# Tanh-gated windowed cross-attention and quantised feed-forward block with residuals

A Trainium2 kernel in raw Bass, and a series of changes to it. Each change is traced through the code, then its result is given.

The kernel normalises x, attends from each query to a window of KW = 4 context positions, adds the gated result to `xres`, normalises again, and runs a quantised GELU feed-forward. Here NB = 4, TB = 8, NT = 32, NP = 16, D = 256 and FC = 8; attention is software-pipelined over 16 pairs of 128-row tiles. In `step(i, k)` each engine works on pairs of different lag: TensorE projects queries and attention outputs and gathers K and V, VectorE makes scores and softmax, ScalarE evacuates PSUM and takes exponentials, and GpSimd weighs V and computes inverse deviations. Most work buffers exist twice and are picked by the pair's parity. Counting semaphores order the engines against each other and also most dependent instructions of one engine.

## The inputs

The reference program's inputs, by name, type and shape:

~~~text
x: float32 [4, 1024, 256]
ctx_1024: float32 [4, 77, 256]
itok_BxS_0_511: int32 [4, 1024]
g_xattn: float32 [1]
g_ffn: float32 [1]
L0_xattn_Wq: float32 [256, 256]
L0_xattn_Wkv: float32 [512, 256]
L0_xattn_Wo: float32 [256, 256]
L0_ffn_W_in: float32 [256, 1024]
L0_ffn_b_in: float32 [1024]
L0_ffn_W_out: float32 [1024, 256]
L0_ffn_b_out: float32 [256]
~~~

## The kernel

This version passes the check below. Parts that the changes do not touch are left out, as marked.

~~~python
from contextlib import ExitStack
import concourse.bass as bass
from concourse import mybir
P = 128
ALU = mybir.AluOpType
ACT = mybir.ActivationFunctionType
AX = mybir.AxisListType
F32 = mybir.dt.float32
F16 = mybir.dt.float16
BF16 = mybir.dt.bfloat16
I16 = mybir.dt.int16
I32 = mybir.dt.int32
LN_EPS = 1e-5
AMAX_FLOOR = 1e-8
W_LEVELS = 127.0
A_LEVELS = 32767.0
NEG = -3.4028234663852886e38
POW2_BITS = 0x7F800000
HALF_TOP = 16384.0
def flamingo_kernel(nc, x, ctx_kv, seg, g_xattn, g_ffn, w_q, w_kv, w_o, w_in, b_in, w_out, b_out, out):
    NB, LQ, D = x.shape
    LKV = ctx_kv.shape[1]
    F = w_in.shape[1]
    H, HD = 16, D // 16
    KW = 4
    U = LKV + KW - 1
    C = D // P
    FC = F // P
    TB = LQ // P
    NT = NB * TB
    NP = NT // 2
    NG = NT // 4
    GT = 4 * P
    SCALE = float(HD) ** -0.5
    with ExitStack() as ctx:
        def sem(name):
            return ctx.enter_context(nc.semaphore(name))
# ... lines 38 to 40 left out
            def __init__(self, start, length):
                self.at, self.end = start, start + length
            def put(self, name, shape, dt):
                n = size[dt]
                for d in shape[1:]:
                    n *= d
                off = (self.at + 31) // 32 * 32
                self.at = off + n
                assert self.at <= self.end, (name, self.at - self.end)
                return nc.alloc_sbuf_tensor_at(name, shape, dt, offset=off)
        HID = FC * GT * 4 * NG
        SLOT = HID // NG
        XN2T = C * NT * P * 4
        RES = NT * D * 4
        KEEP = 13824
# ... lines 56 to 85 left out
        xmax = keep_r.put("xmax", [P, NP], F32)
        consts = keep_r.put("consts", [P, 16], F32)
        ones = keep_r.put("ones", [P, P], F32)
        diag = keep_r.put("diag", [P, P], F32)
        onehot = a_r.put("onehot", [U, KW, NT * P], BF16)
        kvtab = a_r.put("kvtab", [U, NB, 2, 2 * D], F16)
        wqT = a_r.put("wqT", [P, C, D], F32)
        woT = a_r.put("woT", [P, C, D], F32)
        def pair(name, shape, dt=F32):
            return [a_r.put(f"{name}{i}", shape, dt) for i in range(2)]
        xT, q = pair("xT", [P, C, 2 * P]), pair("q", [P, 2, D])
        prod, vsel = pair("prod", [P, KW, D]), pair("vsel", [P, KW, D])
        o, oT, xn2 = pair("o", [P, 2, D]), pair("oT", [P, C, 2 * P]), pair("xn2", [P, 2, D])
        s, e, pr = pair("s", [P, 2, KW, H]), pair("e", [P, 2, KW, H]), pair("pr", [P, 2, KW, H])
        smax, ssum, srec = pair("smax", [P, 2, H]), pair("ssum", [P, 2, H]), pair("srec", [P, 2, H])
        bn1 = a_r.put("bn1", [P, TB, 6], F32)
        mv1, ve1, rstd1 = a_r.put("mv1", [P, NT, 2], F32), a_r.put("ve1", [P, NT], F32), a_r.put("rstd1", [P, NT], F32)
        bn2 = pair("bn2_", [P, 2, 6])
        mv, ve, rstd, nbias = pair("mv", [P, 2, 2]), pair("ve", [P, 2]), pair("rstd", [P, 2]), pair("nbias", [P, 2])
        wq_mean = a_r.put("wq_mean", [P, C], F32)
        ctxT = a_r.put("ctxT", [P, C, NB * U], F32)
        wkvT = pre2_r.put("wkvT", [P, C, 2 * D], F32)
        seg_i = pre_r.put("seg_i", [U, NB * LQ], I32)
        seg_b = pre_r.put("seg_b", [U, NB * LQ], BF16)
        wkv_ld = pre_r.put("wkv_ld", [P, 2 * C, D], F32)
        ctx_ld = pre_r.put("ctx_ld", [U, NB, D], F32)
        wq_ld = pre2_r.put("wq_ld", [P, C, D], F32)
        wo_ld = pre2_r.put("wo_ld", [P, C, D], F32)
        win_ld = pre2_r.put("win_ld", [P, C, F], F32)
        wout_ld = pre2_r.put("wout_ld", [P, FC, D], F32)
        w_i16 = pre2_r.put("w_i16", [P, FC, D], I16)
        win_f16 = pre2_r.put("win_f16", [P, FC, D], F16)
        seg_t = keep_r.put("seg_t", [P, NT], I32)
        seg_f = keep_r.put("seg_f", [P, NT], F32)
        jo = keep_r.put("jo", [U, KW], F32)
        kvp = keep_r.put("kvp", [U, 4, NB], F32)
# ... lines 122 to 129 left out
        bank01 = ctx.enter_context(nc.psum_tensor("bank01", [P, 1024], F32))
        bank23 = ctx.enter_context(nc.psum_tensor("bank23", [P, 1024], F32))
        bank45 = ctx.enter_context(nc.psum_tensor("bank45", [P, 1024], F32))
        bank67 = ctx.enter_context(nc.psum_tensor("bank67", [P, 1024], F32))
# ... lines 134 to 136 left out
        ps_o, ps_y = bank67[:, 0:512], bank67[:, 512:1024]
        s_x = [sem(f"x_loaded{b}") for b in range(NB)]
        s_ctx, s_wkv, s_segb, s_segt = sem("ctx_loaded"), sem("wkv_loaded"), [sem(f"segb_loaded{b}") for b in range(NB)], sem("segt_loaded")
        s_wq, s_wo, s_win, s_wout = sem("wq_loaded"), sem("wo_loaded"), sem("win_loaded"), sem("wout_loaded")
        s_small, s_gate = sem("bin_loaded"), sem("gates_bout_loaded")
        s_ident0, s_ident, s_jo = sem("ident_zeroed"), sem("ident_ready"), sem("jo_ready")
        s_const = sem("consts_ready")
        s_winsc = sem("win_scales_ready")
        s_hhia = sem("hidden_hi_ready_scalar")
        s_ctxTp, s_ctxT, s_wkvTp, s_wkvT = sem("ctxT_in_psum"), sem("ctxT_ready"), sem("wkvT_in_psum"), sem("wkvT_ready")
        s_wqTp, s_wqT, s_woTp, s_woT = sem("wqT_in_psum"), sem("wqT_ready"), sem("woT_in_psum"), sem("woT_ready")
        s_kv, s_kvscale, s_kvhi, s_kvlo = sem("kv_in_psum"), sem("kv_scales"), sem("kv_hi_ready"), sem("kv_lo_ready")
        s_oh, s_neg = sem("onehot_ready"), sem("neg_ready")
        s_winTp, s_winq, s_w8p, s_w8 = sem("winT_in_psum"), sem("win_quantised"), sem("win8_in_psum"), sem("win8_ready")
        s_wout8, s_rel = sem("wout8_ready"), sem("wout_row_ratio")
        s_tanh = sem("tanh_ready")
        s_vc = sem("vector_setup_chain")
        s_bn1, s_mv1, s_ve1, s_rstd1 = sem("stats1_parts"), sem("mean_var1_ready"), sem("var1_eps_ready"), sem("rstd1_ready")
        s_bn2 = sem("stats2_parts")
        s_mv, s_ve, s_rstd, s_nb = sem("mean_var_ready"), sem("var_eps_ready"), sem("rstd_ready"), sem("norm_bias_ready")
        s_wqc = sem("wq_centred")
        s_xTp, s_xT = sem("xT_in_psum"), sem("xT_ready")
        s_qp, s_q = sem("q_in_psum"), sem("q_ready")
        s_kp, s_prod, s_red = sem("k_in_psum"), sem("qk_products"), sem("scores_summed")
        s_masked, s_smax, s_shift = sem("scores_masked"), sem("score_max"), sem("scores_shifted")
        s_exp, s_ssum, s_srec, s_p = sem("exp_ready"), sem("exp_sum"), sem("exp_sum_inv"), sem("probs_ready")
        s_vp, s_vc2 = sem("v_in_psum"), sem("v_copied")
        s_pv, s_pv2, s_o = sem("pv_products"), sem("pv_halves"), sem("o_tile_ready")
        s_oTp, s_oT, s_yp, s_x1 = sem("oT_in_psum"), sem("oT_ready"), sem("attn_out_in_psum"), sem("x1_ready")
        s_xn2, s_xn2Tp, s_xn2T = sem("xn2_ready"), sem("xn2T_in_psum"), sem("xn2T_ready")
        s_xmax = sem("xn2_max")
        s_pace = [sem("pace_vector"), sem("pace_scalar")]
        s_xall, s_qxr, s_qxs = sem("x_amax_diagonal"), sem("x_amax_in_psum"), sem("x_scale_ready")
        s_bias = sem("bout_scaled")
# ... lines 171 to 185 left out
        ON_ACT = (3, FC - 1)
        BIN_AT = NB * U
        def by_dve(f):
            return f - sum(a < f for a in ON_ACT)
        def first(u, n):
            return not isinstance(u, int) or u >= n
        block = ctx.enter_context(nc.Block())
        @block.sync
        def _(sp):
            sp.dma_start(ctx_ld[0:LKV, :, :], ctx_kv.rearrange("b j d -> j b d")).then_inc(s_ctx, 16)
            sp.dma_start(wkv_ld[:], w_kv.rearrange("(c p) d -> p c d", p=P)).then_inc(s_wkv, 16)
            sp.dma_start(xres[:, 0:TB, :], x_d[0]).then_inc(s_x[0], 16)
            sp.dma_start(wo_ld[:], w_o.rearrange("(c p) d -> p c d", p=P)).then_inc(s_wo, 16)
            sp.dma_start(win_ld[:], w_in.rearrange("(c p) f -> p c f", p=P)).then_inc(s_win, 16)
            for b in range(1, NB):
                sp.dma_start(seg_i[:, b * LQ:(b + 1) * LQ], seg[b].partition_broadcast(U)).then_inc(s_segb[b], 16)
            for b in range(1, NB):
                sp.dma_start(xres[:, TB * b:TB * (b + 1), :], x_d[b]).then_inc(s_x[b], 16)
            sp.dma_start(wout_ld[:], w_out.rearrange("(c p) d -> p c d", p=P)).then_inc(s_wout, 16)
            for g in range(NG - 1):
                b, t0 = g * 4 // TB, g * 4 % TB
                sp.wait_ge(s_x1b, g + 1)
                sp.dma_start(out_d[b, :, t0:t0 + 4, :], xres[:, 4 * g:4 * g + 4, :]).then_inc(s_base, 16)
            sp.wait_ge(s_out, 1)
            sp.dma_start(out_d[NB - 1, :, TB - 4:TB - 2, :], y[(NG - 1) % 2][:, 0:2, :]).then_inc(s_last[0], 16)
            sp.wait_ge(s_base, 16 * (NG - 1))
            for k in range(2):
                sp.wait_ge(s_stored[k], 16 * ((NG - k) // 2))
                sp.wait_ge(s_last[k], 16)
        @block.gpsimd
        def _(pool):
            pool.memset(ident[:], 0.0).then_inc(s_ident0, 1)
            pool.memset(ident16[:], 0.0).then_inc(s_ident0, 1)
            pool.memset(ones[:], 1.0).then_inc(s_const, 1)
            pool.memset(consts[:, 0:TB], LN_EPS).then_inc(s_const, 1)
            pool.memset(consts[:, TB:2 * TB], -0.5).then_inc(s_const, 1)
            pool.wait_ge(s_ident0, 2)
            for m in (ident, ident16):
                pool.affine_select(out=m[:], in_=m[:], compare_op=ALU.not_equal, fill=1.0, base=0,
                                   pattern=[[-1, P]], channel_multiplier=1).then_inc(s_ident, 1)
            pool.iota(jo[:], pattern=[[1, KW]], base=0, channel_multiplier=1,
                      allow_small_or_imprecise_dtypes=True).then_inc(s_jo, 1)
            def inv_std1(b):
                at = slice(b * TB, (b + 1) * TB)
                pool.wait_ge(s_mv1, b + 1)
                pool.tensor_tensor(ve1[:, at], mv1[:, at, 1], consts[:, 0:TB], ALU.add).then_inc(s_ve1, 1)
                pool.wait_ge(s_ve1, b + 1)
                pool.tensor_tensor(rstd1[:, at], ve1[:, at], consts[:, TB:2 * TB], ALU.pow).then_inc(s_rstd1, 1)
            def inv_std2(u, k):
                pool.wait_ge(s_mv, u + 1)
                if u >= 2:
                    pool.wait_ge(s_nb, u - 1)
                    pool.wait_ge(s_xn2, u - 1)
                pool.tensor_tensor(ve[k][:], mv[k][:, :, 1], consts[:, 0:2], ALU.add).then_inc(s_ve, 1)
                pool.wait_ge(s_ve, u + 1)
                pool.tensor_tensor(rstd[k][:], ve[k][:], consts[:, TB:TB + 2], ALU.pow).then_inc(s_rstd, 1)
            def weigh_v(u, k, t):
                n = 2 * u + t
                v3 = vsel[t][:].rearrange("p o (h d) -> p (o h) d", h=H)
                pool.wait_ge(s_vc2, n + 1)
                pool.wait_ge(s_p, u + 1)
                pool.tensor_tensor(v3, v3, pr[k][:, t].rearrange("p o h -> p (o h)").unsqueeze(2).broadcast_to([P, KW * H, HD]),
                                   ALU.mult).then_inc(s_pv, 1)
                pool.wait_ge(s_pv, n + 1)
                pool.tensor_tensor(vsel[t][:, 0:2, :], vsel[t][:, 0:2, :], vsel[t][:, 2:4, :], ALU.add).then_inc(s_pv2, 1)
                pool.wait_ge(s_pv2, n + 1)
                if first(u, 2):
                    pool.wait_ge(s_oTp, u - 1)
                pool.tensor_tensor(o[k][:, t, :], vsel[t][:, 0, :], vsel[t][:, 1, :], ALU.add).then_inc(s_o, 1)
            def step(i, k):
                if 4 <= i < NP + 4:
                    inv_std2(i - 4, k)
                if 2 <= i < NP + 2:
                    weigh_v(i - 2, k, 0)
                    if i < NP + 1:
                        weigh_v(i - 2, k, 1)
            pool.wait_ge(s_const, 3)
            inv_std1(0)
            for i in range(NP + 4):
                if 4 <= i <= NB + 2:
                    inv_std1(i - 3)
                step(i, i % 2)
            pool.wait_ge(s_bias, 1)
            for g in range(NG):
                v = xres[:, 4 * g:4 * g + 4, :]
                pool.wait_ge(s_xq, min(g + 3, NG + 1))
                pool.tensor_tensor(v, v, bout[:].unsqueeze(1).broadcast_to([P, 4, D]), ALU.add).then_inc(s_x1b, 1)
            pool.wait_ge(s_base, 16 * (NG - 1))
            for g in range(NG - 1):
                b, t0 = g * 4 // TB, g * 4 % TB
                pool.wait_ge(s_ys, 4 * g + 4)
                pool.dma_start(out_d[b, :, t0:t0 + 4, :], y[g % 2][:], accum_op=ALU.add).then_inc(s_stored[g % 2], 16)
        @block.scalar
        def _(act):
            act.dma_start(ctx_ld[LKV:U, :, :], ctx_kv[:, LKV - 1, :].partition_broadcast(U - LKV)).then_inc(s_ctx, 16)
            act.dma_start(bin_ld[:], b_in.rearrange("(c p) -> c p", p=P)).then_inc(s_small, 16)
            act.dma_start(wq_ld[:], w_q.rearrange("(c p) d -> p c d", p=P)).then_inc(s_wq, 16)
            act.dma_start(seg_i[:, 0:LQ], seg[0].partition_broadcast(U)).then_inc(s_segb[0], 16)
            act.dma_start(seg_t[:].rearrange("p (b t) -> p b t", b=NB), seg.rearrange("b (p t) -> p b t", p=P)).then_inc(s_segt, 16)
            act.dma_start(gates[:, 0:1], g_xattn.partition_broadcast(P)).then_inc(s_gate, 16)
            act.dma_start(gates[:, 1:2], g_ffn.partition_broadcast(P)).then_inc(s_gate, 16)
            act.dma_start(bout[:], b_out.partition_broadcast(P)).then_inc(s_gate, 16)
            def copy(dst, src):
                return act.activation(dst, src, ACT.Copy)
            def hold(i):
                if not isinstance(i, int):
                    act.sem_inc(s_pace[1], 1)
            act.wait_ge(s_ctxTp, 1)
            copy(ctxT[:], bank67[:].rearrange("p (c n) -> p c n", c=C)[:, :, 0:NB * U]).then_inc(s_ctxT, 1)
            copy(bin_[:], bank67[:, BIN_AT:BIN_AT + FC]).then_inc(s_ctxT, 1)
            act.wait_ge(s_wqTp, 1)
            copy(wqT[:].rearrange("p c d -> p (c d)"), ps_o).then_inc(s_wqT, 1)
            def kv_high(b):
                act.wait_ge(s_kvscale, b // 2 + 1)
                t, c0 = kv_ap[b]
                act.activation(kvtab[:, b, 0, :], t[0:U, c0:c0 + 2 * D], ACT.Copy, scale=kvp[:, 2, b:b + 1]).then_inc(s_kvhi, 1)
            def round_win(hf):
                act.wait_ge(s_winsc, hf + 1)
                for f in range(hf * FC // 2, (hf + 1) * FC // 2):
                    at = f % (FC // 2) * D
                    ins = act.activation(w_i16[:, f, :], wide[hf][:, at:at + D], ACT.Copy, scale=sc_win[:, f:f + 1])
                ins.then_inc(s_winq, 1)
                act.wait_ge(s_winq, 2 * hf + 1)
                fs = slice(hf * FC // 2, (hf + 1) * FC // 2)
                copy(win_f16[:, fs, :], w_i16[:, fs, :]).then_inc(s_winq, 1)
            def norm2(u, k):
# ... lines 312 to 315 left out
                for t in range(2 if u < NP - 1 else 1):
                    ins = act.activation(xn2[k][:, t, :], xres[:, 2 * u + t, :], ACT.Identity,
                                         bias=nbias[k][:, t:t + 1], scale=rstd[k][:, t:t + 1])
                ins.then_inc(s_xn2, 1)
            def evac_oT(u, k):
                act.wait_ge(s_oTp, u + 1)
                if first(u, 2):
                    act.wait_ge(s_yp, u - 1)
                copy(oT[k][:].rearrange("p c n -> p (c n)"), ps_o).then_inc(s_oT, 1)
            def copy_v(u, t):
                n = 2 * u + t
                act.wait_ge(s_vp, n + 1)
                if first(n, 2):
                    act.wait_ge(s_o, n - 1)
                copy(vsel[t][:].rearrange("p o d -> p (o d)"), ps_v[:]).then_inc(s_vc2, 1)
            def exp(u, k):
                act.wait_ge(s_shift, u + 1)
                act.activation(e[k][:].rearrange("p t o h -> p (t o h)"), s[k][:].rearrange("p t o h -> p (t o h)"),
                               ACT.Exp, scale=SCALE).then_inc(s_exp, 1)
            def evac_xn2T(u, k):
                act.wait_ge(s_xn2Tp, u + 1)
                hold(u)
                copy(xn2T[:, u // 2, :, k * 2 * P:(k + 1) * 2 * P], ps_t.rearrange("p (c n) -> p c n", c=C)).then_inc(s_xn2T, 1)
            def evac_xT(u, k):
                act.wait_ge(s_xTp, u + 1)
                if first(u, 2):
                    act.wait_ge(s_qp, u - 1)
                copy(xT[k][:].rearrange("p c n -> p (c n)"), ps_t).then_inc(s_xT, 1)
            def evac_q(u, k):
                act.wait_ge(s_qp, u + 1)
                if first(u, 2):
                    act.wait_ge(s_prod, 2 * u - 2)
                act.wait_ge(s_rstd1, u // (TB // 2) + 1)
                for t in range(2):
                    ins = act.activation(q[k][:, t, :], ps_q[:, t * D:(t + 1) * D], ACT.Copy,
                                         scale=rstd1[:, 2 * u + t:2 * u + t + 1])
                ins.then_inc(s_q, 1)
            def keep_win8(hf):
                act.wait_ge(s_w8p, hf + 1)
                copy(win8[:, :, hf * F // 2:(hf + 1) * F // 2],
                     bank67[:, hf * 512:(hf + 1) * 512].bitcast(F16).rearrange("p (c f) -> p c f", c=C)).then_inc(s_w8, 1)
            def step(i, k):
                on = lambda lag: lag <= i < NP + lag
                if i == NP + 1:
                    copy_v(i - 2, 0)
                if on(2):
                    exp(i - 2, k)
                if on(2) and i < NP + 1:
                    copy_v(i - 2, 0)
                if on(5):
                    evac_xn2T(i - 5, 1 - k)
                if on(3):
                    evac_oT(i - 3, 1 - k)
                if on(2) and i < NP + 1:
                    copy_v(i - 2, 1)
                if on(0):
                    evac_xT(i, k)
                if on(4):
                    norm2(i - 4, k)
                if on(0):
                    evac_q(i, k)
            evac_xT(0, 0)
            act.wait_ge(s_woTp, 1)
            copy(woT[:].rearrange("p c d -> p (c d)"), ps_y).then_inc(s_woT, 1)
            kv_high(0)
            kv_high(1)
            evac_q(0, 0)
            act.wait_ge(s_gate, 48)
            act.activation(tanhs[:], gates[:], ACT.Tanh).then_inc(s_tanh, 1)
            step(1, 1)
            kv_high(2)
            kv_high(3)
            for i in range(2, NP + 2):
                step(i, i % 2)
            evac_oT(NP - 1, 1)
            evac_xn2T(NP - 3, 1)
            norm2(NP - 2, 0)
            round_win(0)
            norm2(NP - 1, 1)
            evac_xn2T(NP - 2, 0)
            keep_win8(0)
            evac_xn2T(NP - 1, 1)
            round_win(1)
            keep_win8(1)
            act.wait_ge(s_qxs, 1)
            act.activation(qx[:, 6:7], consts[:, 0:1], ACT.Gelu)
            def gelu(g, k):
                for f in range(FC):
                    act.wait_ge(s_z, g * FC + f + 1)
                    hold(g)
                    bank = wide[f // 2 % 4][:, (f % 2) * 512:(f % 2) * 512 + GT]
                    act.activation(hidden[:, g, f, :], bank, ACT.Gelu, bias=bin_[:, f:f + 1],
                                   scale=zscale[:, f:f + 1]).then_inc(s_h, 1)
            with act.Fori(0, NG) as g:
                gelu(g, 0)
            act.wait_ge(s_qhs, 2)
            act.wait_ge(s_rel, 1)
            def round_h(g, k):
                for m in range(FC // 2):
# ... lines 415 to 419 left out
                    act.activation(hq[m][:, c0:2, :], hidden[:, g, 2 * m + c0:2 * m + 2, :], ACT.Copy,
                                   scale=qh[:, 3:4]).then_inc(s_hq, 1)
                    f = 2 * m + 1
                    if f in ON_ACT:
# ... lines 424 to 429 left out
                        act.activation(hhi[f][:], hq[m][:, 1, :], ACT.Copy,
                                       scale=rel_wout[:, f:f + 1]).then_inc(s_hhia, 1)
            def scale_out(g, k):
                if first(g, 2):
                    act.wait_ge(s_stored[k], 8 * g - 8 * k)
                for t in range(4):
                    act.wait_ge(s_acc, g * 4 + t + 1)
                    bank = wide[2 * k + t // 2][:, (t % 2) * 512:(t % 2) * 512 + D]
                    act.activation(y[k][:, t, :], bank, ACT.Copy, scale=qh[:, 5:6]).then_inc(s_ys, 1)
            act.activation(hq[0][:, 0, :], hidden[:, 0, 0, :], ACT.Copy, scale=qh[:, 3:4]).then_inc(s_hq0, 1)
            round_h(0, 0)
            for g in range(1, 4):
# ... lines 442 to 447 left out
            act.wait_ge(s_out, 2)
            act.dma_start(out_d[NB - 1, :, TB - 2:TB, :], y[(NG - 1) % 2][:, 2:4, :]).then_inc(s_last[1], 16)
        @block.tensor
        def _(pe):
# ... lines 452 to 465 left out
            def weight_T(dst, ld, landed, n, done):
                pe.wait_ge(landed, n)
                for r in range(C):
                    for c in range(C):
                        mm = pe.transpose(dst[:, c * D + r * P:c * D + (r + 1) * P], ld[:, r, c * P:(c + 1) * P], ident[:])
                mm.then_inc(done, 1)
            pe.wait_ge(s_ctxT, 2)
            pe.wait_ge(s_wkvT, 1)
            def project_kv(b):
                t, c0 = kv_ap[b]
                for c in range(C):
                    mm = pe.matmul(t[0:U, c0:c0 + 2 * D], ctxT[:, c, b * U:(b + 1) * U], wkvT[:, c, :],
                                   start=(c == 0), stop=(c == C - 1))
                mm.then_inc(s_kv, 1)
# ... lines 480 to 503 left out
            def gather_k(u, t):
                n = 2 * u + t
                if first(n, 1):
                    pe.wait_ge(s_prod, n)
                gather(ps_k, 0, u, t, s_kp)
            def gather_v(u, t):
                n = 2 * u + t
                if first(n, 1):
                    pe.wait_ge(s_vc2, n)
                gather(ps_v, D, u, t, s_vp)
            def project(dst, src, w, done):
                for t in range(2):
                    for c in range(C):
                        mm = pe.matmul(dst[:, t * D:(t + 1) * D], src[:, c, t * P:(t + 1) * P], w[:, c, :],
                                       start=(c == 0), stop=(c == C - 1))
                mm.then_inc(done, 1)
            def attn_out(u, k):
                pe.wait_ge(s_oT, u + 1)
                if first(u, 1):
                    pe.wait_ge(s_x1, u)
                project(ps_y, oT[k], woT, s_yp)
# ... lines 525 to 536 left out
            def transpose_x(u, k):
                pe.wait_ge(s_x[u // (TB // 2)], 16)
                if first(u, 5):
                    pe.wait_ge(s_xn2T, u - 4)
# ... lines 541 to 547 left out
            def queries(u, k):
                pe.wait_ge(s_xT, u + 1)
                if first(u, 1):
                    pe.wait_ge(s_q, u)
                project(ps_q, xT[k], wqT, s_qp)
            def step(i, k):
                on = lambda lag: lag <= i < NP + lag
                if on(2):
                    gather_v(i - 2, 0)
                if on(5):
                    transpose_xn2(i - 5, 1 - k)
                if on(3):
                    transpose_o(i - 3, 1 - k)
                if on(2):
                    gather_v(i - 2, 1)
                if on(1):
                    gather_k(i - 1, 1)
                if on(3):
                    attn_out(i - 3, 1 - k)
                if on(0):
                    transpose_x(i, k)
                    gather_k(i, 0)
                    queries(i, k)
            def win_T(hf):
                for f in range(FC // 2):
                    for c in range(C):
                        fc = hf * (FC // 2) + f
                        mm = pe.transpose(wide[hf][:, f * D + c * P:f * D + (c + 1) * P], win_ld[:, c, fc * P:(fc + 1) * P], ident[:])
                mm.then_inc(s_winTp, 1)
            def win_back(hf):
                pe.wait_ge(s_winq, 2 * hf + 2)
                w8p = bank67[:, hf * 512:(hf + 1) * 512].bitcast(F16).rearrange("p (c f) -> p c f", c=C)
                for f in range(FC // 2):
                    for c in range(C):
                        mm = pe.transpose(w8p[:, c, f * P:(f + 1) * P], win_f16[:, hf * (FC // 2) + f, c * P:(c + 1) * P], ident16[:])
                mm.then_inc(s_w8p, 1)
# ... lines 584 to 594 left out
            def spread(psum, ready, done):
                pe.wait_ge(ready, 1)
                pe.matmul(psum, ones[:], diag[:], start=True, stop=True).then_inc(done, 1)
# ... lines 598 to 600 left out
            step(2, 0)
            pe.wait_ge(s_kvlo, NB)
            for i in range(3, NP + 1):
                if 4 <= i <= NB + 1:
# ... lines 605 to 628 left out
            def expand(g, k):
                if first(g, 1):
                    pe.wait_ge(s_xq, g + 2)
                for f in range(FC):
# ... lines 633 to 639 left out
                    for c in range(C):
                        for part in (xhi, xlo):
                            if isinstance(g, int) and g == 0 and f == 0:
                                pe.wait_ge(s_xhi if part is xhi else s_xq, c + 1)
                            mm = pe.matmul(bank, win8[:, c, f * P:(f + 1) * P], part[k][:, c, :],
                                           start=(at == 0), stop=(at == 2 * C - 1))
# ... lines 646 to 680 left out
        def _(dve):
            chain = [0]
            def link(ins):
                chain[0] += 1
                ins.then_inc(s_vc, 1)
                dve.wait_ge(s_vc, chain[0])
            def hold(u):
                if not isinstance(u, int):
                    dve.sem_inc(s_pace[0], 1)
            def stats1(b):
                dve.wait_ge(s_x[b], 16)
                if b:
                    dve.wait_ge(s_mv1, b)
                for t in range(TB):
                    ins = dve.bn_stats(bn1[:, t, :], xres[:, b * TB + t, :])
                ins.then_inc(s_bn1, 1)
                dve.wait_ge(s_bn1, b + 1)
                for t in range(TB):
                    ins = dve.bn_aggr(mv1[:, b * TB + t, :], bn1[:, t, :])
                ins.then_inc(s_mv1, 1)
            def stats2(u, k):
                dve.wait_ge(s_x1, u + 1)
                for t in range(2):
                    ins = dve.bn_stats(bn2[k][:, t, :], xres[:, 2 * u + t, :])
                ins.then_inc(s_bn2, 1)
            def aggregate(u, k):
                dve.wait_ge(s_bn2, u + 1)
                if u >= 2:
                    dve.wait_ge(s_nb, u - 1)
                for t in range(2):
                    ins = dve.bn_aggr(mv[k][:, t, :], bn2[k][:, t, :])
                ins.then_inc(s_mv, 1)
            def norm_bias(u, k):
                dve.wait_ge(s_rstd, u + 1)
                if u >= 2:
                    dve.wait_ge(s_xn2, u - 1)
                for t in range(2):
                    ins = dve.tensor_scalar(nbias[k][:, t:t + 1], mv[k][:, t, 0:1], rstd[k][:, t:t + 1], -1.0, ALU.mult, ALU.mult)
                ins.then_inc(s_nb, 1)
            def centre_wq():
                dve.wait_ge(s_wq, 16)
                link(dve.tensor_reduce(wq_mean[:], wq_ld[:], AX.X, ALU.add))
                link(dve.tensor_scalar(wq_mean[:], wq_mean[:], -1.0 / D, None, ALU.mult))
                for c in range(C):
                    ins = dve.tensor_scalar(wq_ld[:, c, :], wq_ld[:, c, :], wq_mean[:, c:c + 1], None, ALU.add)
                ins.then_inc(s_wqc, 1)
            def qk(u, k, t):
                n = 2 * u + t
                dve.wait_ge(s_q, u + 1)
                dve.wait_ge(s_kp, n + 1)
                dve.tensor_tensor(prod[t][:], ps_k[:].rearrange("p (o d) -> p o d", o=KW),
                                  q[k][:, t, :].unsqueeze(1).broadcast_to([P, KW, D]), ALU.mult).then_inc(s_prod, 1)
            def qk_sum(u, k, t):
                n = 2 * u + t
                dve.wait_ge(s_prod, n + 1)
                dve.tensor_reduce(s[k][:, t].rearrange("p o h -> p (o h)"),
                                  prod[t][:].rearrange("p o (h d) -> p (o h) d", h=H), AX.X, ALU.add).then_inc(s_red, 1)
            def mask(u, k):
                s3 = s[k][:].rearrange("p t o h -> p (t o) h")
                dve.wait_ge(s_red, 2 * u + 2)
                dve.tensor_tensor(s3, s3, neg[:, bass.ds(2 * u, 2), :].rearrange("p t o -> p (t o)").unsqueeze(2)
                                  .broadcast_to([P, 2 * KW, H]), ALU.add).then_inc(s_masked, 1)
            def score_max(u, k):
                dve.wait_ge(s_masked, u + 1)
                dve.tensor_reduce(smax[k][:], s[k][:].rearrange("p t o h -> p t h o"), AX.X, ALU.max).then_inc(s_smax, 1)
            def shift(u, k):
                dve.wait_ge(s_smax, u + 1)
                dve.tensor_tensor(s[k][:], s[k][:], smax[k][:].unsqueeze(2).broadcast_to([P, 2, KW, H]),
                                  ALU.subtract).then_inc(s_shift, 1)
            def exp_sum(u, k):
                dve.wait_ge(s_exp, u + 1)
                dve.tensor_reduce(ssum[k][:], e[k][:].rearrange("p t o h -> p t h o"), AX.X, ALU.add).then_inc(s_ssum, 1)
            def inv_sum(u, k):
                dve.wait_ge(s_ssum, u + 1)
                dve.reciprocal(srec[k][:], ssum[k][:]).then_inc(s_srec, 1)
            def probs(u, k):
                dve.wait_ge(s_srec, u + 1)
                if first(u, 2):
                    dve.wait_ge(s_pv, 2 * u - 2)
                dve.tensor_tensor(pr[k][:], e[k][:], srec[k][:].unsqueeze(2).broadcast_to([P, 2, KW, H]),
                                  ALU.mult).then_inc(s_p, 1)
            def weigh_last(u, k):
                dve.wait_ge(s_vp, 2 * NP)
                dve.wait_ge(s_p, NP)
                dve.tensor_tensor(prod[1][:].rearrange("p o (h d) -> p (o h) d", h=H), ps_v[:].rearrange("p (n d) -> p n d", d=HD),
                                  pr[k][:, 1].rearrange("p o h -> p (o h)").unsqueeze(2).broadcast_to([P, KW * H, HD]),
                                  ALU.mult).then_inc(s_lastpv, 1)
                dve.wait_ge(s_lastpv, 1)
                dve.wait_ge(s_oTp, u - 1)
                dve.tensor_reduce(o[k][:, 1, :], prod[1][:].rearrange("p o d -> p d o"), AX.X, ALU.add).then_inc(s_olast, 1)
            def residual(u, k):
                xv = xres[:, bass.ds(2 * u, 2), :].rearrange("p t d -> p (t d)")
                dve.wait_ge(s_yp, u + 1)
                hold(u)
                dve.scalar_tensor_tensor(out=xv, in0=ps_y, scalar=tanhs[:, 0:1], in1=xv, op0=ALU.mult,
                                         op1=ALU.add).then_inc(s_x1, 1)
            def largest(u, k):
                dve.wait_ge(s_xn2, u + 1)
                hold(u)
                dve.tensor_reduce(xmax[:, bass.ds(u, 1)], xn2[k][:].rearrange("p t d -> p (t d)"), AX.X, ALU.max,
                                  apply_absolute_value=True).then_inc(s_xmax, 1)
            def step(i, k):
                on = lambda lag: not isinstance(i, int) or lag <= i < NP + lag
                if on(4):
                    stats2(i - 4, k)
                if on(2):
                    exp_sum(i - 2, k)
                if on(4):
                    aggregate(i - 4, k)
                if on(2):
                    inv_sum(i - 2, k)
                    probs(i - 2, k)
                if on(1):
                    qk(i - 1, 1 - k, 0)
                if on(4):
                    norm_bias(i - 4, k)
                if on(1):
                    qk_sum(i - 1, 1 - k, 0)
                    qk(i - 1, 1 - k, 1)
                    qk_sum(i - 1, 1 - k, 1)
                if i == NP + 1:
                    weigh_last(i - 2, k)
                if on(5):
                    largest(i - 5, 1 - k)
                if on(3):
                    residual(i - 3, 1 - k)
                if on(1):
                    mask(i - 1, 1 - k)
                    score_max(i - 1, 1 - k)
                    shift(i - 1, 1 - k)
            def clamp_seg(b):
                dve.wait_ge(s_segb[b], 16)
                link(dve.tensor_scalar(seg_b[:, b * LQ:(b + 1) * LQ].rearrange("u (t p) -> u t p", t=TB),
                                       seg_i[:, b * LQ:(b + 1) * LQ].rearrange("u (p t) -> u t p", t=TB),
                                       float(U - 1), 0.0, ALU.min, ALU.max))
            def make_onehot(b):
                for off in range(KW):
                    ins = dve.tensor_scalar(onehot[:, off, b * LQ:(b + 1) * LQ], seg_b[:, b * LQ:(b + 1) * LQ],
                                            jo[:, off:off + 1], kvp[:, 3, b:b + 1], ALU.is_equal, ALU.mult)
                ins.then_inc(s_oh, 1)
            def kv_scales(b):
                v = slice(b, b + 2)
                dve.wait_ge(s_kv, b + 2)
                link(dve.tensor_reduce(kvp[:, 0, v], kv_ap[b][0][0:U, :].rearrange("u (b n) -> u b n", b=2), AX.X, ALU.max,
# ... lines 825 to 830 left out
            def kv_low(b):
                dve.wait_ge(s_kvhi, b + 1)
                t, c0 = kv_ap[b]
                dve.scalar_tensor_tensor(out=kvtab[:, b, 1, :], in0=t[0:U, c0:c0 + 2 * D], scalar=kvp[:, 2, b:b + 1],
                                         in1=kvtab[:, b, 0, :], op0=ALU.mult, op1=ALU.subtract).then_inc(s_kvlo, 1)
            def win_amax(hf):
                v = slice(hf * FC // 2, (hf + 1) * FC // 2)
                dve.wait_ge(s_winTp, hf + 1)
                link(dve.tensor_reduce(amax_win[:, v], wide[hf][:].rearrange("p (f d) -> p f d", f=FC // 2), AX.X, ALU.max,
                                       apply_absolute_value=True))
            def win_levels(hf):
                v = slice(hf * FC // 2, (hf + 1) * FC // 2)
                link(dve.tensor_scalar(amax_win[:, v], amax_win[:, v], AMAX_FLOOR, None, ALU.max))
                link(dve.reciprocal(sc_win[:, v], amax_win[:, v]))
                dve.tensor_scalar(sc_win[:, v], sc_win[:, v], W_LEVELS, None, ALU.mult).then_inc(s_winsc, 1)
# ... lines 846 to 857 left out
            for off in range(KW):
                ins = dve.tensor_scalar(neg[:, :, off], seg_f[:], float(off), NEG, ALU.is_lt, ALU.mult)
            ins.then_inc(s_neg, 1)
            dve.wait_ge(s_neg, 1)
            step(1, 1)
            kv_scales(2)
            def top_of(psum, ready, out):
                dve.wait_ge(ready, 1)
                link(dve.tensor_reduce(out, psum, AX.X, ALU.max))
# ... lines 867 to 870 left out
            link(dve.tensor_reduce(top_wout[:, 0:1], amax_wout[:], AX.X, ALU.max))
            dve.tensor_scalar(diag[:], ident[:], top_wout[:, 0:1], None, ALU.mult).then_inc(s_wrow, 1)
            link(dve.reciprocal(sc_wout[:], amax_wout[:]))
            link(dve.tensor_scalar(sc_wout[:], sc_wout[:], W_LEVELS, None, ALU.mult))
            top_of(ps_v[:, 0:P], s_wall, top_wout[:, 1:2])
            link(dve.reciprocal(top_wout[:, 2:3], top_wout[:, 1:2]))
            dve.tensor_scalar(rel_wout[:], amax_wout[:], top_wout[:, 2:3], None, ALU.mult).then_inc(s_rel, 1)
            step(2, 0)
            kv_low(2)
            kv_low(3)
            clamp_seg(1)
            make_onehot(1)
            dve.wait_ge(s_tanh, 1)
            step(3, 1)
            for i in range(4, NP + 1):
                if i <= NB + 2:
                    stats1(i - 3)
                step(i, i % 2)
                if i <= NB + 1:
                    clamp_seg(i - 2)
                    make_onehot(i - 2)
            stats2(NP - 3, 1)
            exp_sum(NP - 1, 1)
            aggregate(NP - 3, 1)
            inv_sum(NP - 1, 1)
            probs(NP - 1, 1)
            norm_bias(NP - 3, 1)
            weigh_last(NP - 1, 1)
            largest(NP - 4, 0)
            residual(NP - 2, 0)
            stats2(NP - 2, 0)
            aggregate(NP - 2, 0)
            win_amax(0)
            win_levels(0)
            norm_bias(NP - 2, 0)
            largest(NP - 3, 1)
            residual(NP - 1, 1)
            stats2(NP - 1, 1)
            aggregate(NP - 1, 1)
            win_amax(1)
            norm_bias(NP - 1, 1)
            dve.wait_ge(s_nb, NP)
            dve.wait_ge(s_xn2Tp, NP - 2)
            dve.tensor_scalar(xn2[1][:, 1, :], xres[:, 2 * NP - 1, :], rstd[1][:, 1:2], nbias[1][:, 1:2], ALU.mult,
                              ALU.add).then_inc(s_xn2b, 1)
            largest(NP - 2, 0)
            win_levels(1)
            dve.wait_ge(s_xn2b, 1)
            largest(NP - 1, 1)
            dve.wait_ge(s_xmax, NP)
            link(dve.tensor_reduce(qx[:, 0:1], xmax[:], AX.X, ALU.max))
            dve.tensor_scalar(diag[:], ident[:], qx[:, 0:1], None, ALU.mult).then_inc(s_xall, 1)
            dve.tensor_scalar(bout[:], bout[:], tanhs[:, 1:2], None, ALU.mult).then_inc(s_bias, 1)
            top_of(ps_q[:, 0:P], s_qxr, qx[:, 1:2])
            link(dve.tensor_scalar(qx[:, 2:3], qx[:, 1:2], AMAX_FLOOR, 1.0 / A_LEVELS, ALU.max, ALU.mult))
# ... lines 926 to 942 left out
            def hidden_max(g, m):
                dve.wait_ge(s_h, g * FC + 2 * m + 2)
                hold(g)
                dve.tensor_reduce(hmax[:, bass.ds(g * (FC // 2) + m, 1)], hidden[:, g, 2 * m:2 * m + 2, :], AX.XY, ALU.max,
                                  apply_absolute_value=True).then_inc(s_hm, 1)
            def stage_b(g, k, last=False):
                for m in range(FC // 2):
                    if not (isinstance(g, int) and g == NG - 1 and m == FC // 2 - 1):
                        hidden_max(g, m)
                if not last:
                    quantise_x(g + 2, k)
# ... lines 954 to 999 left out
            def split_h(g):
                high(g, 0)
                for f in range(1, FC):
                    high(g, f)
                    low(g, f - 1)
                low(g, FC - 1)
# ... lines 1006 to 1010 left out
            for hf in range(2):
# ... lines 1012 to 1014 left out
                dve.scalar_tensor_tensor(out=y[k][:, 2 * hf:2 * hf + 2, :], in0=acc, scalar=qh[:, 5:6],
                                         in1=xres[:, 4 * (NG - 1) + 2 * hf:4 * (NG - 1) + 2 * hf + 2, :], op0=ALU.mult,
                                         op1=ALU.add).then_inc(s_out, 1)
_INS = ["x", "ctx_1024", "itok_BxS_0_511", "g_xattn", "g_ffn", "L0_xattn_Wq", "L0_xattn_Wkv", "L0_xattn_Wo",
        "L0_ffn_W_in", "L0_ffn_b_in", "L0_ffn_W_out", "L0_ffn_b_out"]
def kernel(**inputs):
# ... lines 1021 to 1026 left out
    for name in _INS:
        a = _np.ascontiguousarray(inputs[name])
        arrays[f"in_{name}_dram"] = a
        args.append(nc.dram_tensor(f"in_{name}_dram", a.shape, _mybir.dt.from_np(a.dtype), kind="ExternalInput").ap())
    out = nc.dram_tensor("out_dram", arrays["in_x_dram"].shape, _mybir.dt.float32, kind="ExternalOutput").ap()
# ... lines 1032 to 1035 left out
~~~

## The check

Each version is built for the chip and then run in the instruction-level simulator with its race detector on. The run must end, and the outputs must be finite and agree with the reference within bounds. A version can fail by a data race (a PSUM bank conflict among them), a semaphore race, a deadlock, NaN or inf, wrong values, a read of memory that it has not written, or a refusal by the build. The simulator fills memory that was never written with NaN and refuses most reads of bytes that still belong to an earlier tile.

## Change 1, to the kernel above

~~~diff
--- before.py
+++ after.py
@@ -802,10 +802,11 @@
                     weigh_last(i - 2, k)
                 if on(5):
                     largest(i - 5, 1 - k)
+                if on(1):
+                    mask(i - 1, 1 - k)
                 if on(3):
                     residual(i - 3, 1 - k)
                 if on(1):
-                    mask(i - 1, 1 - k)
                     score_max(i - 1, 1 - k)
                     shift(i - 1, 1 - k)
             def clamp_seg(b):
@@ -903,7 +904,6 @@
             win_amax(0)
             win_levels(0)
             norm_bias(NP - 2, 0)
-            largest(NP - 3, 1)
             residual(NP - 1, 1)
             stats2(NP - 1, 1)
             aggregate(NP - 1, 1)
~~~

The change moves `mask` ahead of `residual` in the Vector engine's `step` and removes the call `largest(NP - 3, 1)` from the tail. Two things are to be checked: whether `s_masked` still follows both `qk_sum` results and precedes `score_max` for every pair, and whether `s_xmax` reaches each count waited for, with every column of `xmax` written before it is reduced.

`mask(u, k)` waits for `s_red` at 2u + 2, and both `qk_sum` calls of pair u stand before it in `step`. `residual` now follows `mask`; it writes `xres` and touches neither `s` nor `neg`. `score_max` waits for `s_masked` at u + 1, and `mask` runs once for each u from 0 to 15. This place holds.

`s_xmax` is incremented in `largest`, on the Vector engine's own queue. `step` calls `largest(i - 5, 1 - k)` for i from 5 to 16, so for u = 0 to 11, which makes 12 increments. The tail keeps `largest(NP - 4, 0)`, `largest(NP - 2, 0)` and `largest(NP - 1, 1)`. The total is 15, and column 13 of `xmax` has no writer.

`dve.wait_ge(s_xmax, NP)` asks for 16. All `largest` calls stand before it, so the missing increment cannot come. The increments of `s_xall` and `s_bias` stand behind it. GpSimd therefore stays at `pool.wait_ge(s_bias, 1)`, gives no `s_x1b`, and the Sync engine stays at `sp.wait_ge(s_x1b, g + 1)`. The run cannot end.

Verdict: it deadlocks.

Result: the version deadlocked.

~~~text
DeadlockException: Deadlock detected!
simulate(): machine quiescent with 40 timeline(s) still parked — deadlock:
  core 0 I-1045: parked on SemWait { wait: SyncWait { sync_type: semaphore, id: 139, ant_name: Some("win8_in_psum"), wait_mode: sem_ge_imm, wait_value: Some(2), wait_reg: None }, receive_overhead_ns: 8 }
  core 0 I-1047: parked on DeviceAcquire { device: Engine { engine: Activation, component: WAIT_STAGE }, role: OTHER, parts: DeviceParts { mask: 65535, mode: 0 } }
  core 0 I-1049: parked on DeviceAcquire { device: Engine { engine: Activation, component: WAIT_STAGE }, role: OTHER, parts: DeviceParts { mask: 65535, mode: 0 } }
  core 0 I-181: parked on SemWait { wait: SyncWait { sync_type: semaphore, id: 201, ant_name: Some("x1_with_bias"), wait_mode: sem_ge_imm, wait_value: Some(1), wait_reg: None }, receive_overhead_ns: 0 }
[cut]
~~~

## Change 2, to the kernel above

~~~diff
--- before.py
+++ after.py
@@ -262,8 +262,8 @@
             pool.wait_ge(s_const, 3)
             inv_std1(0)
             for i in range(NP + 4):
-                if 4 <= i <= NB + 2:
-                    inv_std1(i - 3)
+                if i in (4, 6, 8):
+                    inv_std1(i // 2 - 1)
                 step(i, i % 2)
             pool.wait_ge(s_bias, 1)
             for g in range(NG):
~~~

The change makes GpSimd call `inv_std1` for batches one to three at steps 4, 6 and 8 instead of at consecutive steps from 4. Two things are to be checked: whether each batch's `s_rstd1` increment can arrive before `evac_q` needs it without a circular wait, and whether every batch after the first still gets exactly one `inv_std1` call.

`evac_q(u, k)` waits for `s_rstd1` at `u // (TB // 2) + 1`, which is 2 from u = 4, 3 from u = 8 and 4 from u = 12. GpSimd makes these counts at i = 4, 6 and 8, ahead of its own `step(i, i % 2)`. Its earlier steps reach `weigh_v` for u up to 1, 3 and 5, and `inv_std2` for u up to 3. `weigh_v(u)` takes `copy_v(u)` and `probs(u)` from steps u + 2; `inv_std2(u)` takes `aggregate(u)` from step u + 4. All of these, and their waits for pair u - 2, lie in steps up to 3, 5 and 7.

`s_mv1` reaches 2, 3 and 4 through the Vector engine's `stats1(i - 3)` before its steps 4, 5 and 6. That function waits for `s_x[b]` and its own counts. The Vector engine's steps 4 and 5, which stand before the later two calls, wait in `norm_bias` for `inv_std2` of GpSimd's steps 4 and 5, and these stand before i = 6 and i = 8. Each chain thus ends below steps 4, 8 and 12, where `evac_q` waits, so no circle forms.

`range(NP + 4)` is 0 to 19 and contains 4, 6 and 8, for which `i // 2 - 1` gives 1, 2 and 3. `inv_std1(0)` stands before the loop. The four calls run in batch order, each writes its own `at` slice, and `s_ve1` and `s_rstd1` each rise by one per call, to 4.

Verdict: it passes the check.

Result: the version passed the check.

## Change 3, to the kernel above

~~~diff
--- before.py
+++ after.py
@@ -907,7 +907,7 @@
             residual(NP - 1, 1)
             stats2(NP - 1, 1)
             aggregate(NP - 1, 1)
-            win_amax(1)
+            largest(NP - 3, 1)
             norm_bias(NP - 1, 1)
             dve.wait_ge(s_nb, NP)
             dve.wait_ge(s_xn2Tp, NP - 2)
~~~

The change replaces the call `win_amax(1)` in the Vector engine's tail with a call `largest(NP - 3, 1)`. Two things are to be checked: whether each `largest` call reads `xn2[1]` and counts in `s_xmax` in step with the writers and waiters of both, and whether the second half of `amax_win` is written before `win_levels(1)` reads it.

`largest(NP - 3, 1)` now stands twice in the tail, once before `residual(NP - 1, 1)` and once after `aggregate(NP - 1, 1)`. Both wait for `s_xn2` at 14, read `xn2[1]` and write column 13 of `xmax`. `step` gives 12 increments of `s_xmax` and the tail now five, 17 in all. `dve.wait_ge(s_xmax, NP)` is met at 16, which is reached with `largest(NP - 2, 0)`, so it no longer covers `largest(NP - 1, 1)` and column 15. That is a fault, but the wait stands after `win_levels(1)` in the queue.

`win_amax(hf)` fills `amax_win[:, v]` with v from `hf * FC // 2` to `(hf + 1) * FC // 2`. With FC = 8, `win_amax(0)` writes columns 0 to 3, and the removed `win_amax(1)` wrote columns 4 to 7. `win_levels(1)` begins with `dve.tensor_scalar(amax_win[:, v], amax_win[:, v], AMAX_FLOOR, None, ALU.max)` on columns 4 to 7.

It stands after `largest(NP - 2, 0)` and before `largest(NP - 1, 1)`, so this read comes before the short wait. It reads bytes of `amax_win` that nothing wrote. On a chip the scales of half of `w_in` would come from whatever those bytes held.

Verdict: it reads memory that it has not written, or goes out of bounds.

Result: the version read memory that it had not written, or went out of bounds.

~~~text
RuntimeError: Attempt to read data for sbuf tensor amax_win_62 (id: 19) accessed memory that's uninitialized
~~~
